# Scratch storage for the node work of windows that the kept groups finish late, in a one-layer GNN kernel with a manual schedule

A Trainium2 kernel in Tile, reviewed for correctness before it was run.

## The reference

~~~python
import numpy as np
import jax
import jax.numpy as jnp
def _softmax(x, axis=-1):
    return jax.nn.softmax(x, axis=axis)
def _gelu(x):
    return jax.nn.gelu(x, approximate=True)
def _silu(x):
    return jax.nn.silu(x)
def _sigmoid(x):
    return jax.nn.sigmoid(x)
def _layernorm(x, axis=-1, eps=1e-05):
    m = jnp.mean(x, axis=axis, keepdims=True)
    v = jnp.var(x, axis=axis, keepdims=True)
    return (x - m) / jnp.sqrt(v + eps)
def _scatter_add(tgt, idx, src, axis=0):
    return tgt.at[idx].add(src)
def _segment_sum(src, seg, n):
    return jax.ops.segment_sum(src, seg, n)
kernel_name = 'mk_gnn_preln_d1_gnn_r8_3109e3'
def setup_inputs(seed: int=0):
    np.random.seed(seed)
    _w = jnp.asarray
    def _rec_inputs():
        import jax
        import jax.numpy as jnp
        _gk = jax.random.key(seed)
        x = -0.0003713 + 1 * jax.random.normal(jax.random.fold_in(_gk, 1), (6250, 256), jnp.float32)
        _s = jax.random.randint(jax.random.fold_in(_gk, 2), (100000,), 0, 6250, jnp.int32)
        _d = jax.random.randint(jax.random.fold_in(_gk, 3), (100000,), 0, 6250, jnp.int32)
        _loop = jnp.arange(6250, dtype=jnp.int32)
        src = jnp.concatenate([_s, _d, _loop])
        dst = jnp.concatenate([_d, _s, _loop])
        _o = jnp.argsort(dst, stable=True)
        src = src[_o]
        dst = dst[_o]
        edge_attr_65 = 0.000166551 + 1.00014 * jax.random.normal(jax.random.fold_in(_gk, 11), (206250, 65), jnp.float32)
        return (x, src, dst, edge_attr_65)
    x, src, dst, edge_attr_65 = _rec_inputs()
    def _L0_gnn_setup():
        import jax, jax.numpy as jnp
        import numpy as np
        N_NODES = 6250
        N_EDGES = 100000
        D = 256
        F_EDGE = 64
        LN_EPS = 1e-05
        key = jax.random.key(seed)
        ks = jax.random.split(key, 12)
        s = 0.05
        return {'x': jax.random.normal(ks[0], (N_NODES, D), jnp.float32), 'edge_index': jax.random.randint(ks[1], (2, N_EDGES), 0, N_NODES, jnp.int64), 'edge_attr': jax.random.normal(ks[2], (N_EDGES, F_EDGE + 1), jnp.float32), 'W_e1': jax.random.normal(ks[3], (D, F_EDGE), jnp.float32) * s, 'b_e1': jnp.zeros((D,), jnp.float32), 'W_e2': jax.random.normal(ks[4], (D, D), jnp.float32) * s, 'b_e2': jnp.zeros((D,), jnp.float32), 'W_le': jax.random.normal(ks[5], (D, D), jnp.float32) * s, 'b_le': jnp.zeros((D,), jnp.float32), 'W_g1': jax.random.normal(ks[6], (D, D), jnp.float32) * s, 'b_g1': jnp.zeros((D,), jnp.float32), 'ln_g': jnp.ones((D,), jnp.float32), 'ln_b': jnp.zeros((D,), jnp.float32), 'W_g2': jax.random.normal(ks[7], (D, D), jnp.float32) * s, 'b_g2': jnp.zeros((D,), jnp.float32)}
    _L0_gnn_all = _L0_gnn_setup()
    _L0_gnn_in = {k: v for k, v in _L0_gnn_all.items() if k in ('W_e1', 'b_e1', 'W_e2', 'b_e2', 'W_le', 'b_le', 'W_g1', 'b_g1', 'ln_g', 'ln_b', 'W_g2', 'b_g2')}
    del _L0_gnn_all
    return {'x': x, 'src': src, 'dst': dst, 'edge_attr_65': edge_attr_65, 'L0_gnn_W_e1': _L0_gnn_in['W_e1'], 'L0_gnn_b_e1': _L0_gnn_in['b_e1'], 'L0_gnn_W_e2': _L0_gnn_in['W_e2'], 'L0_gnn_b_e2': _L0_gnn_in['b_e2'], 'L0_gnn_W_le': _L0_gnn_in['W_le'], 'L0_gnn_b_le': _L0_gnn_in['b_le'], 'L0_gnn_W_g1': _L0_gnn_in['W_g1'], 'L0_gnn_b_g1': _L0_gnn_in['b_g1'], 'L0_gnn_ln_g': _L0_gnn_in['ln_g'], 'L0_gnn_ln_b': _L0_gnn_in['ln_b'], 'L0_gnn_W_g2': _L0_gnn_in['W_g2'], 'L0_gnn_b_g2': _L0_gnn_in['b_g2']}
def reference(x, src, dst, edge_attr_65, L0_gnn_W_e1, L0_gnn_b_e1, L0_gnn_W_e2, L0_gnn_b_e2, L0_gnn_W_le, L0_gnn_b_le, L0_gnn_W_g1, L0_gnn_b_g1, L0_gnn_ln_g, L0_gnn_ln_b, L0_gnn_W_g2, L0_gnn_b_g2):
    import jax
    import jax.numpy as jnp
    def _L0_gnn_ref(x, edge_index, edge_attr, W_e1, b_e1, W_e2, b_e2, W_le, b_le, W_g1, b_g1, ln_g, ln_b, W_g2, b_g2):
        import jax, jax.numpy as jnp
        import numpy as np
        N_NODES = 6250
        N_EDGES = 100000
        D = 256
        F_EDGE = 64
        LN_EPS = 1e-05
        polarity = jnp.clip(edge_attr[:, 0:1], 0.0, 1.0)
        raw = edge_attr[:, 1:]
        e = jax.nn.relu(raw @ W_e1.T + b_e1) @ W_e2.T + b_e2
        gated = e * (polarity + 0.01)
        edge_emb = gated @ W_le.T + b_le
        src, dst = (edge_index[0], edge_index[1])
        msg = jax.nn.relu(x[src] + edge_emb)
        aggr = jax.ops.segment_sum(msg, dst, num_segments=x.shape[0])
        h = (x + aggr) @ W_g1.T + b_g1
        mu = jnp.mean(h, axis=-1, keepdims=True)
        var = jnp.mean(jnp.square(h - mu), axis=-1, keepdims=True)
        hn = (h - mu) * jax.lax.rsqrt(var + LN_EPS) * ln_g + ln_b
        return jax.nn.relu(hn) @ W_g2.T + b_g2
    edge_index = jnp.stack([src, dst])
    h = jnp.maximum(_layernorm(x, axis=-1), 0.0)
    x = x + _L0_gnn_ref(h, edge_index, edge_attr_65, L0_gnn_W_e1, L0_gnn_b_e1, L0_gnn_W_e2, L0_gnn_b_e2, L0_gnn_W_le, L0_gnn_b_le, L0_gnn_W_g1, L0_gnn_b_g1, L0_gnn_ln_g, L0_gnn_ln_b, L0_gnn_W_g2, L0_gnn_b_g2)
    return x
_drawn_inputs = setup_inputs
def setup_inputs(seed=0):
    import zlib
    import numpy as np
    out = dict(_drawn_inputs(seed))
    spreads = {'L0_gnn_b_e1': (0.0, 2.0),
     'L0_gnn_b_e2': (0.0, 0.445),
     'L0_gnn_b_le': (0.0, 0.1),
     'L0_gnn_b_g1': (0.0, 2.0),
     'L0_gnn_ln_g': (1.0, 0.2),
     'L0_gnn_ln_b': (0.0, 0.1),
     'L0_gnn_b_g2': (0.0, 0.1)}
    factors = {'edge_attr_65': 4.079, 'L0_gnn_W_e1': 4.893}
    for name, (base, spread) in spreads.items():
        noise = np.random.default_rng([zlib.crc32(name.encode()), seed]).standard_normal(out[name].shape)
        drawn = base * np.exp(spread * noise) if base else spread * noise
        out[name] = jnp.asarray(drawn.astype(out[name].dtype))
    for name, factor in factors.items():
        out[name] = (out[name] * factor).astype(out[name].dtype)
    return out
~~~

## The kernel before

This version deadlocked:

~~~text
DeadlockException: Deadlock detected!
Tile xt3_11823 (needed by I-11824, InstDMACopy from kernel.py::185) is waiting for a slot of tag 'xt3' (without tag= or offset=, a tile's tag is its name) of pool 'nd' (bufs=3); all of that tag's slots are held by xt3_11592, xt3_11806, xt3_11809.
If the tiles on a line above must be live at the same time, raise bufs= for their tag or give some of them another tag.
  line 1060, in kernel: with tile.TileContext(nc) as tc:
~~~

Parts that the change does not touch are left out, as marked.

~~~python
from collections import deque
from contextlib import ExitStack
import concourse.bass as bass
import concourse.tile as tile
from concourse import mybir
from concourse.masks import make_identity, make_lower_triangular
from concourse._compat import with_exitstack
F32 = mybir.dt.float32
I32 = mybir.dt.int32
AF = mybir.ActivationFunctionType
ALU = mybir.AluOpType
AX = mybir.AxisListType
PSUM = bass.MemoryType.PSUM
DRAM = bass.MemoryType.DRAM
P = 128
N = 6250
D = 256
F = 64
E = 206250
EPS = 1e-5
NW = -(-N // P)
S = 4
L = 6
W = 32
GE = S * L * P
NF = E // GE
NB = NF * L + 1
NT = NB * S
NG = NF + 1
NP = -(-NB // 2)
FAR = NG - 2
MARGIN = 768
DEG = E // N
LEAD = 22
BANKS = 7
RAW = 4
HG = 16 + RAW
KEPT = 2 * L * 2
EVERY = 24
SEEDS = 2
FEW = 6
QUIET = (0, 1)
TURN = 1
CH = 4
AHEAD = 10
CLEAR = 4
# ... lines 47 to 72 left out
def gnn_kernel(ctx: ExitStack, tc: tile.TileContext, x, src_c, dst_c, dst_r, pol_c, raw_t, w_e1t, w_e2,
               w_let, w_g1t, w_g2t, vec_c, row_v, x_t, out):
    nc = tc.nc
    const = ctx.enter_context(tc.tile_pool(name="const", bufs=1))
    dram = ctx.enter_context(tc.tile_pool(name="dram", bufs=1, space=DRAM))
    hb_d = dram.tile([N, D], F32, name="hb_d")
    st_d = dram.tile([NW, 2, P], F32, name="st_d")
    sum_d = dram.tile([N + W, 2, D], F32, name="sum_d")
    zero_d = dram.tile([P, 2, D], F32, name="zero_d")
    def load(name, shape, src, eng):
        t = const.tile(shape, src.dtype, name=name)
# ... lines 84 to 87 left out
    ident = const.tile([P, P], F32, name="ident")
    eps_t = const.tile([P, 1], F32, name="eps_t")
    zero_c = const.tile([P, 1], F32, name="zero_c")
    we1_s = const.tile([P, D], F32, name="we1_s")
    wc_s = const.tile([P, 2, D], F32, name="wc_s")
    bc_s = const.tile([P, 2, D], F32, name="bc_s")
    src_s = const.tile([P, NT], I32, name="src_s")
    pol_s = const.tile([P, NT], F32, name="pol_s")
    rel = const.tile([P, NT], F32, name="rel")
    base_b = const.tile([P, NG, S], F32, name="base_b")
    rowid = const.tile([P, NG], F32, name="rowid")
    rs_s = const.tile([P, NW], F32, name="rs_s")
    nm_s = const.tile([P, NW], F32, name="nm_s")
    iota_w = const.tile([P, W], F32, name="iota_w")
    iota_p = const.tile([P, P], F32, name="iota_p")
    mid = const.tile([P, NG], F32, name="mid")
    ones = const.tile([P, P], F32, name="ones")
    bad_i = const.tile([1, 1], I32, name="bad_i")
    def behind(ins, other):
        if other is not None:
            tc.add_manual_dep(ins.ins, other.ins.name, mybir.DependencyInfo(
# ... lines 109 to 113 left out
    def row_stats(pool, p, t, row_of, mv=None):
        if mv is None:
            mv = pool.tile([P, t, 2], F32, name=f"mv{t}")
        for i in range(t):
            st = pool.tile([P, 6], F32, name="st")
# ... lines 119 to 124 left out
    def finish_nodes(nd, ps, w, n):
        r = w * P
        def turn(a, pool=nd, name="aT"):
# ... lines 128 to 131 left out
            aT = pool.tile([P, 2, P], F32, name=name)
            if n == P:
                ps.read(nc.scalar.activation(aT, pt[:, 0, :].rearrange("p (c n) -> p c n", c=2), AF.Copy))
            else:
                for c in range(2):
                    nc.scalar.activation(aT[:, c, :n], pt[:, 0, c * P:c * P + n], AF.Copy)
            return aT
        def first(aT, bias_by_pe=False):
# ... lines 140 to 146 left out
            hs = nd.tile([P, D], F32, name="hs")
            if bias_by_pe:
                hb = ph[:, 0, :]
            else:
                hb = hs
                ps.read(nc.vector.tensor_add(hs[:n], ph[:n, 0, :], bg1_b[:n]))
            mv = row_stats(nd, n, 1, lambda i: hb[:n])
            rs = nd.tile([P, 1], F32, name="rs1")
            one_over_std(rs[:n], mv, n)
            nc.vector.tensor_scalar(hs[:n], hb[:n], mv[:n, 0, 0:1], rs[:n], op0=ALU.subtract, op1=ALU.mult)
            return hs
        def second(hs):
# ... lines 159 to 162 left out
            nT = nd.tile([P, 2, P], F32, name="nT")
# ... lines 164 to 168 left out
        def third(nT, xt):
# ... lines 170 to 176 left out
            ot = nd.tile([P, D], F32, name="ot")
            ps.read(nc.vector.tensor_add(ot[:n], po[:n, 0, :], xt[:n]))
            for i, (a, b) in enumerate(spread_out(n)):
                eng = nc.scalar if i else nc.sync
                eng.dma_start(out=out[bass.ds(r + a, b - a), :], in_=ot[a:b])
        def load_x():
            xt = nd.tile([P, D], F32, name="xt3")
# ... lines 184 to 189 left out
    NU = 2 * NB
    fast = ExitStack()
    fast.enter_context(tc.manual_schedule())
    with fast:
        big = ExitStack()
        ld = big.enter_context(tc.tile_pool(name="ld", bufs=2))
        sel_p = big.enter_context(tc.tile_pool(name="sel", bufs=1))
        e1_p = big.enter_context(tc.tile_pool(name="e1", bufs=1))
        msg_p = big.enter_context(tc.tile_pool(name="msg", bufs=1))
        hx_p = big.enter_context(tc.tile_pool(name="hx", bufs=1))
        psz = big.enter_context(tc.tile_pool(name="psz", bufs=1, space=PSUM))
        psd = big.enter_context(tc.tile_pool(name="psd", bufs=1, space=PSUM))
        raw, fours, sel, e1, hg, msg, ms = {}, {}, {}, {}, {}, {}, {}
        pd = psd.tile([P, 2, D], F32, name="pd")
        features = [e1_p.tile([P, 2, 512], F32, name=f"e1{i}") for i in range(8)]
        evictions = {}
        places = [hx_p.tile([P, 2, D], F32, name=f"hx{i}") for i in range(RAW)]
        kept = [msg_p.tile([P, 2, D], F32, name=f"msg{i}") for i in range(KEPT)]
        select_in = [sel_p.tile([P, L * S, W], F32, name=f"sel{i}") for i in range(3)]
        users, formerly = {}, {}
        class Bank:
            def __init__(self, tile):
                self.tile, self.held, self.whole, self.last = tile, False, False, 0
                self.reader = self.writer = None
        class Banks:
            def __init__(self):
                self.all = [Bank(psz.tile([P, 2, D], F32, name=f"pz{i}")) for i in range(BANKS)]
# ... lines 217 to 238 left out
        def load_pair(q):
# ... lines 240 to 242 left out
            if k == 0:
                fours[t] = ld.tile([P, 2, 512], F32, name="raw")
# ... lines 245 to 249 left out
        def first_layer(q):
# ... lines 251 to 256 left out
            for c in range(2):
                for s in range(len(bs)):
                    bank[s, c] = k = ps.take(True)
                    k.held = True
                    olds[s, c] = k.reader
                    k.before = k.writer if k.reader is not None else None
                for s, b in enumerate(bs):
                    z[c] = nc.tensor.matmul(bank[s, c].tile.rearrange("p a b -> p (a b)"),
# ... lines 265 to 268 left out
                    if s == 0:
                        for other in range(1, len(bs)):
                            behind(z[c], olds[other, c])
            for c in range(2):
                for s, b in enumerate(bs):
                    pe = bank[s, c].tile.rearrange("p a b -> p (a b)")
                    if s == 1 and (c == 1 or q > FEW):
                        a = nc.vector.tensor_scalar(e1[b][:, c, :], pe, be1_s[:, c:c + 1], 0.0, op0=ALU.add,
                                                    op1=ALU.max)
                    else:
                        a = nc.scalar.activation(e1[b][:, c, :], pe, AF.Relu, bias=be1_s[:, c:c + 1])
                    behind(a, z[c])
# ... lines 281 to 284 left out
                    ps.touch(bank[s, c])
            raw.pop(q)
        def plain(u):
            return u < LEAD and u % 3 == 1
        def products_of(u, bank, seeded):
# ... lines 290 to 296 left out
            if v == 1:
                e1.pop(b)
        def edge_part(u):
            if u in seeds:
# ... lines 301 to 304 left out
            products_of(u, bank, False)
            msg[u] = kept[u]
            if plain(u):
                a = nc.scalar.activation(msg[u], bank.tile, AF.Copy)
            else:
                a = nc.vector.tensor_add(msg[u], bank.tile, bc_s)
            apart_from(a, before)
# ... lines 312 to 314 left out
        def seed(u):
            if KEPT <= u < NU and u not in seeds:
                bank = ps.take(True, True)
                bank.held = True
# ... lines 319 to 352 left out
        warm = const.tile([P, 1], F32, name="warm")
# ... lines 354 to 357 left out
        src_0 = const.tile([P, 2 * RAW], I32, name="src_0")
        mv_0 = const.tile([P, 2 * RAW, 2], F32, name="mv_0")
        rs_0 = const.tile([P, 2 * RAW], F32, name="rs_0")
        nm_0 = const.tile([P, 2 * RAW], F32, name="nm_0")
# ... lines 362 to 364 left out
        w0 = early.enter_context(tc.tile_pool(name="w0", bufs=1))
        wle_s = w0.tile([P, 2, D], F32, name="wle_s")
        nc.sync.dma_start(out=wle_s, in_=vec(w_let))
        we2_s = w0.tile([P, 2, D], F32, name="we2_s")
# ... lines 369 to 372 left out
        p32 = const.tile([P, 1], F32, name="p32")
# ... lines 374 to 383 left out
        dst_f = w0.tile([P, NT], F32, name="dst_f")
        be2_b = w0.tile([P, 2, P], F32, name="be2_b")
        with tc.tile_pool(name="p1", bufs=4) as p1, tc.tile_pool(name="p1x", bufs=11) as p1x:
            parts = list(chunks())
            xts, mvs = {}, {}
            units = iter(range(LEAD))
            def load_rows(k, halves=1):
                if k < len(parts):
                    t0, p, t = parts[k]
                    xts[k] = p1x.tile([P, CH, D], F32, name="xt")
# ... lines 394 to 397 left out
            def stats(k, i0, i1):
                t0, p, t = parts[k]
                if i0 == 0:
                    mvs[k] = p1.tile([P, CH, 2], F32, name="mvx")
# ... lines 402 to 406 left out
            def nodes_out(k):
# ... lines 408 to 410 left out
                nc.vector.scalar_tensor_tensor(nm, mvs[k][:p, :t, 0], -1.0, rs, op0=ALU.mult, op1=ALU.mult)
                xt = xts.pop(k)
                for i in range(t):
                    nc.scalar.activation(xt[:p, i, :], xt[:p, i, :], AF.Relu, bias=nm_s[:p, t0 + i:t0 + i + 1],
                                         scale=rs_s[:p, t0 + i:t0 + i + 1])
                hb = p1.tile([P, CH, D], F32, name="hb")
# ... lines 417 to 420 left out
            def product():
                for k in range(2):
# ... lines 423 to 426 left out
                    if k:
                        nc.scalar.activation(wc_s[:, k, :], pw[:, 0, :], AF.Copy)
                    else:
                        nc.vector.tensor_copy(wc_s[:, k, :], pw[:, 0, :])
            def offset():
# ... lines 432 to 438 left out
            rows_b = const.tile([P, 3, D], F32, name="rows_b")
# ... lines 440 to 451 left out
            lists = {3: (src_s, src_c), 9: (dst_f.bitcast(I32), dst_c), 11: (pol_s, pol_c)}
            for k in range(len(parts) + 1):
                last = len(parts) - 1
                if k < last - 1:
                    stats(k, 0, 2)
# ... lines 457 to 468 left out
                if k < last:
                    stats(k, 2 if k < last - 1 else 0, CH)
                    root(k)
                if k == 0:
# ... lines 473 to 496 left out
        wg1_s = const.tile([P, 2, D], F32, name="wg1_s")
        wg2_s = const.tile([P, 2, D], F32, name="wg2_s")
# ... lines 499 to 513 left out
        def stats_out():
# ... lines 515 to 517 left out
            st_s = w0.tile([NW, 2, P], F32, name="st_s")
# ... lines 519 to 528 left out
        far = w0.tile([P, 2, NG], F32, name="far")
        ends = w0.tile([P, 4], F32, name="ends")
        bad = w0.tile([P, 4], F32, name="bad")
        bad4 = w0.tile([4, 1], F32, name="bad4")
        apart = w0.tile([P, FAR * S], F32, name="apart")
# ... lines 534 to 554 left out
            nc.vector.tensor_scalar(bad[:, 2:3], ends[:, 2:3], float(GE // 2 + MARGIN), None, op0=ALU.is_gt)
            nc.vector.tensor_scalar(bad[:, 3:4], ends[:, 3:4], float(W), None, op0=ALU.is_lt)
        def count():
            pq = ps()
            nc.tensor.matmul(pq[:4, 0, 0:1], bad, ones[:, 0:1], start=True, stop=True)
            nc.vector.tensor_copy(bad4, pq[:4, 0, 0:1])
        def total():
            pq = ps()
            nc.tensor.matmul(pq[:1, 0, 0:1], bad4, ones[0:4, 0:1], start=True, stop=True)
            nc.vector.tensor_copy(bad_i, pq[:1, 0, 0:1])
        with tc.tile_pool(name="hg", bufs=1) as hg_p, tc.tile_pool(name="ms", bufs=4) as ms_p, \
                tc.tile_pool(name="sel2", bufs=6) as sel2_p, tc.tile_pool(name="ab", bufs=2) as ab_p, \
                tc.tile_pool(name="nh", bufs=2) as nh, tc.tile_pool(name="nd", bufs=3) as nd, \
                tc.tile_pool(name="nk", bufs=1) as nk:
            base_i = nk.tile([1, NG * S], I32, name="base_i")
            zrow = nk.tile([P, D], F32, name="zrow")
            free = deque((hg_p.tile([P, 2, D], F32, name=f"hg{i}"), ()) for i in range(RAW, HG))
            fetched = RAW
            order = list(range(KEPT, NU))
            beside = {}
            for r in range(RAW, KEPT):
                i = KEPT + EVERY * (r - RAW + 1)
                beside[i] = r
                order.insert(order.index(i), r)
            order = deque(order)
            acc = {}
            done = {}
            made = KEPT
            summed = KEPT // 4
            def gathers():
                while free and order:
                    u = order.popleft()
                    hg[u], formerly[u] = free.popleft()
                    for i in range(2):
                        g = nc.gpsimd.indirect_dma_start(
                            out=hg[u][:, i, :], out_offset=None, in_=hb_d,
                            in_offset=bass.IndirectOffsetOnAxis(ap=src_s[:, 2 * u + i:2 * u + i + 1], axis=0))
                        apart_from(g, *formerly[u])
            def select(g):
                return [(g, lambda k=k: rows_of_blocks(g, k)) for k in range(0, len(blocks_of(g)), 2)]
            def rows_of_blocks(g, k):
                t = (g * L + k) * S
                n = min(2, len(blocks_of(g)) - k) * S
                if k == 0:
                    sel[g] = select_in[g % 2 if g >= KEPT // (2 * L) else 2]
                nc.vector.scalar_tensor_tensor(
                    sel[g][:, k * S:k * S + n, :], iota_w.rearrange("p (o w) -> p o w", o=1).to_broadcast([P, n, W]),
                    zero_c, rel[:, t:t + n].rearrange("p (t o) -> p t o", o=1).to_broadcast([P, n, W]), op0=ALU.add,
                    op1=ALU.is_equal)
            def piece():
                due_now = [s for s in steps if s[0] <= now][:1]
                if due_now:
                    steps.remove(due_now[0])
                    due_now[0][1]()
                elif rest:
                    rest.popleft()[1]()
            def whole(u):
                bank = seeds.pop(u)
                for i in range(2):
                    product = nc.vector.scalar_tensor_tensor(
                        hg[u][:, i, :], bank.tile[:, i, :], pol_s[:, 2 * u + i:2 * u + i + 1], hg[u][:, i, :],
                        op0=ALU.mult, op1=ALU.add)
                    apart_from(product, *formerly[u])
                    users.setdefault(u, []).append(product)
                    if u == NU - 1:
                        nc.scalar.activation(hg[u][:, i, :], hg[u][:, i, :], AF.Relu)
                bank.reader = product
                bank.held = False
                ps.touch(bank)
                if u < NU - 1:
                    done[u] = product, nc.scalar.activation(hg[u], hg[u], AF.Relu)
                    apart_from(done[u][1], *formerly[u])
                    users[u].append(done[u][1])
            def whole_kept(u):
                m = msg[u]
                if u < RAW:
                    nc.vector.tensor_add(hg[u], hg[u], ble_b.rearrange("p (o d) -> p o d", o=1).to_broadcast([P, 2, D]))
                if plain(u):
                    nc.vector.tensor_add(m, m, bc_s)
                for i in range(2):
                    nc.vector.scalar_tensor_tensor(m[:, i, :], m[:, i, :], pol_s[:, 2 * u + i:2 * u + i + 1],
                                                   hg[u][:, i, :], op0=ALU.mult, op1=ALU.add)
                nc.scalar.activation(m, m, AF.Relu)
                free.append((hg[u], ()))
                hg[u] = m
                u += 1
                if u % (2 * L) == 0:
                    g = u // (2 * L) - 1
                    rest.extend(select(g))
                    ready.append(g)
            def add_up(b, newest=()):
                g = group_of(b)
                k = b - g * L
                early = g < KEPT // (2 * L)
                if k == 0:
                    acc[g] = ps()[:, 0, :] if early or g == NG - 1 else pd[:, g % 2, :]
                    for s in [s for s in rest if s[0] == g or early and s[0] < KEPT // (2 * L)]:
                        rest.remove(s)
                        s[1]()
                for j in range(S):
                    m = hg[2 * b + j // 2]
                    z = nc.tensor.matmul(acc[g][j * W:(j + 1) * W, :], sel[g][:, k * S + j, :], m[:, j % 2, :],
                                         start=k == 0, stop=b == blocks_of(g)[-1])
                    if j == 0:
                        for other in newest:
                            behind(z, other)
                for u in (2 * b, 2 * b + 1):
                    if early:
                        hg.pop(u)
                    else:
                        free.append((hg.pop(u), users.pop(u, ())))
                        formerly.pop(u, None)
                return g if b == blocks_of(g)[-1] else None
            def keep(g):
                if g is not None:
                    ms[g] = ms_p.tile([P, D], F32, name="ms")
                    if g != NG - 2:
                        nc.scalar.activation(ms[g], acc.pop(g), AF.Copy)
                    else:
                        nc.vector.tensor_copy(ms[g], acc.pop(g))
                    sel.pop(g)
                    if g < FAR:
                        soon(1, lambda: rows_out(g, 0))
                        soon(2, lambda: rows_out(g, 1))
                    for w in range(NW):
                        if groups_of(w)[0] == g + CLEAR:
                            soon(6, lambda w=w: clear(w))
                        if w in left and g in left[w]:
                            left[w].remove(g)
                            if not left[w]:
                                far_work(w)
                        elif groups_of(w)[-1] == g:
                            late.pop(w)()
                        elif groups_of(w)[-1] == g + 1 == FAR:
                            late[w] = node_work(w)
            def add_pairs(last=False):
                nonlocal summed
                whole_groups = []
                pairs = 0
                while summed + pairs < NP and min(4 * (summed + pairs) + 4, NU) < made + last:
                    pairs += 1
                for g in ready:
                    for b in blocks_of(g):
                        whole_groups.append(add_up(b))
                    keep(g)
                    whole_groups.pop()
                ready.clear()
                for _ in range(pairs):
                    newest = done.get(4 * summed + 3, ())
                    for b in (2 * summed, 2 * summed + 1):
                        if b < NB:
                            whole_groups.append(add_up(b, newest))
                            newest = ()
                            if b % L == 0 and group_of(b) + 1 < NG:
                                rest.extend(select(group_of(b) + 1))
                    summed += 1
                for g in whole_groups:
                    keep(g)
            todo = {}
            now = 0
            late = {}
            steps = deque()
            rest = deque()
            ready = []
            left = {w: set(groups_of(w)) for w in range(NW) if groups_of(w)[-1] < FAR}
            ending = {-2: [], -1: []}
            moves = {}
            firsts = {}
            def soon(n, fn):
                moves.setdefault(now + n, []).append(fn)
            def clear(w):
                if groups_of(w)[-1] < FAR:
                    wide = "(q r) i d -> q (r i d)"
                    nc.sync.dma_start(out=sum_d[w * P:(w + 1) * P].rearrange(wide, q=16),
                                      in_=zero_d.rearrange(wide, q=16))
            def rows_out(g, k):
                if k == 0:
                    _, firsts[g] = nc.values_load_multi_w_load_instructions(
                        base_i[0:1, g * S:(g + 1) * S], engines=[mybir.EngineType.SP], min_val=0, max_val=N,
                        skip_runtime_bounds_check_because="a row of a node")
                for i in range(2):
                    j = 2 * k + i
                    nc.sync.dma_start(out=sum_d[bass.ds(firsts[g][j], W), i, :], in_=ms[g][j * W:(j + 1) * W, :])
            def far_work(w):
                box = {}
                turn, first, second, third, load_x, offset = finish_nodes(nd, ps, w, P)
                def h_of_x():
                    box["xt"] = load_x()
                    box["h"] = nh.tile([P, 2, P], F32, name="stb").rearrange("p a b -> p (a b)")
                def load():
                    nc.scalar.activation(box["h"], box["xt"], AF.Relu, bias=nm_s[:, w:w + 1], scale=rs_s[:, w:w + 1])
                    box["ab"] = ab_p.tile([P, 2, D], F32, name="ab")
                    nc.sync.dma_start(out=box["ab"], in_=sum_d[w * P:(w + 1) * P])
                def add(i):
                    nc.vector.tensor_add(box["h"], box["h"], box["ab"][:, i, :])
                def turned():
                    box["hT"] = turn(box["h"], nh, "hT")
                    at(now + 3, one)
                def one():
                    box["hs"] = first(box["hT"])
                    at(now + 5, two)
                def two():
                    box["nT"] = second(box["hs"])
                    at(now + 4, lambda: third(box["nT"], box["xt"]))
                soon(1, h_of_x)
                soon(4, load)
                steps.extend((now + 6, lambda i=i: add(i)) for i in range(2))
                steps.append((now + 7, lambda: offset(box["xt"])))
                at(now + 9, turned)
            def at(u, fn):
                todo.setdefault(max(u, now), deque()).append(fn)
            def node_work(w, spread_now=False):
                n = min(P, N - w * P)
                gs = groups_of(w)
                box = {}
                far_apart = (3, 5, 4) if gs[-1] < NG - 3 else (2, 3, 2)
                turn, first, second, third, load_x, offset = finish_nodes(nd, ps, w, n)
                def spread():
                    box["xt"] = load_x()
                    box["hT"] = nh.tile([P, 2, P], F32, name="hT")
                    nc.sync.dma_start(out=box["hT"][:, :, :n], in_=x_t[:, :, w * P:w * P + n])
                    st = nh.tile([P, 2, P], F32, name="stb")
                    nc.sync.dma_start(out=st, in_=st_d[w:w + 1].to_broadcast([P, 2, P]))
                    box["st"] = st
                    box["sel2"] = []
                    for g in gs:
                        s2 = sel2_p.tile([P, P], F32, name="s2")
                        nc.vector.tensor_scalar(s2, iota_p, rowid[:, g:g + 1], float(-w * P), op0=ALU.subtract,
                                                op1=ALU.is_equal)
                        box["sel2"].append(s2)
                    steps.extend((now + 3, lambda i=i, c=c: ready(i, c)) for i in range(2) for c in range(2))
                    steps.append((now + 3, lambda: offset(box["xt"])))
                def ready(i, c):
                    hT, st = box["hT"], box["st"]
                    nc.vector.scalar_tensor_tensor(hT[:, c, :n], hT[:, c, :n], zero_c, st[:, i, :n], op0=ALU.add,
                                                   op1=(ALU.mult, ALU.add)[i])
                def sums_of(part):
                    for c in range(2):
                        if part[0] == gs[0]:
                            box["pa", c] = ps()[:, 0, :n]
                        for g in part:
                            nc.tensor.matmul(box["pa", c], ms[g][:, c * P:(c + 1) * P],
                                             box["sel2"][gs.index(g)][:, :n], start=g == gs[0], stop=g == gs[-1])
                def halves_out():
                    hT = box["hT"]
                    for c in range(2):
                        nc.vector.scalar_tensor_tensor(hT[:, c, :n], hT[:, c, :n], 0.0, box["pa", c], op0=ALU.max,
                                                       op1=ALU.add)
                def rows_of():
                    hT = box["hT"]
                    pa = ps()
                    for c in range(2):
                        for i, g in enumerate(gs):
                            nc.tensor.matmul(pa[:, c, :n], ms[g][:, c * P:(c + 1) * P], box["sel2"][i][:, :n],
                                             start=i == 0, stop=i == len(gs) - 1)
                    nc.vector.scalar_tensor_tensor(hT[:, :, :n], hT[:, :, :n], 0.0, pa[:, :, :n], op0=ALU.max,
                                                   op1=ALU.add)
                    if gs[-1] < NG - 2:
                        at(now + far_apart[0], one)
                def one():
                    box["hs"] = first(box["hT"], gs[-1] >= NG - 2)
                    if gs[-1] < NG - 2:
                        at(now + far_apart[1], two)
                def two():
                    box["nT"] = second(box["hs"])
                    if gs[-1] < NG - 2:
                        at(now + far_apart[2], three)
                def three():
                    third(box["nT"], box["xt"])
                if spread_now:
                    spread()
                else:
                    at(now + 2, spread)
                if gs[-1] < NG - 2:
                    return lambda: at(now + 2, rows_of)
                ending[gs[-1] - NG].append((sums_of, halves_out, rows_of, one, two, three, gs))
                return lambda: None
            def due():
                fns = todo.pop(now, deque())
                if fns and not (by_two(now // 4) and now % 8 in QUIET):
                    fns.popleft()()
                if fns:
                    todo.setdefault(now + 1, deque()).extendleft(reversed(fns))
            gathers()
            sums = add_pairs
            def strips():
                rows_of_edges()
                rest.extend(select(KEPT // (2 * L)))
            for i, fn in ((0, first_rows), (1, strips), (5, row_numbers), (6, stats_out),
                          (8, node_weights)):
                at(LEAD + i, fn)
            now = LEAD
            for w in range(NW):
                if groups_of(w)[0] < CLEAR:
                    soon(8, lambda w=w: clear(w))
            for i, fn in enumerate((by_group(0, ALU.max), by_group(1, ALU.min), by_row(0, ALU.max), by_row(1, ALU.min),
                                    strips_apart, verdict, count, total)):
                at(LEAD + 22 + 5 * i, fn)
            flag = None
            for u in range(LEAD, NU):
                now = u
                def between():
                    nonlocal made
                    seed(u + SEEDS)
                    piece()
                    if KEPT <= u < NU - 1:
                        whole(u)
                        made += 1
                    r = u - LEAD if u < LEAD + RAW else beside.get(u - 1)
                    if r is not None:
                        whole_kept(r)
                forward(u, between)
                gathers()
                due()
                for fn in moves.pop(now, []):
                    fn()
                if len(rest) > 3:
                    piece()
                if u == NU - 24:
# ... lines 874 to 878 left out
            while todo:
                now = min(todo)
                for fn in todo.pop(now):
                    fn()
            assert not moves
# ... lines 884 to 911 left out
def any_order(tc, dram, v):
    nc = tc.nc
    acc_d = dram.tile([N + P, D], F32, name="acc_d")
# ... lines 915 to 917 left out
    T = 2 * S
    with tc.tile_pool(name="sc", bufs=1) as sc, tc.tile_pool(name="sk", bufs=2) as sk, \
            tc.tile_pool(name="sp1", bufs=1, space=PSUM) as sp1, tc.tile_pool(name="sp2", bufs=2, space=PSUM) as sp2:
        tri = sc.tile([P, P], F32, name="tri")
        make_lower_triangular(nc, tri, 1.0, diag=True)
        spare = sc.tile([P, 1], F32, name="spare")
        nc.gpsimd.iota(spare, pattern=[[0, 1]], base=N, channel_multiplier=1, allow_small_or_imprecise_dtypes=True)
        zero = sc.tile([P, D], F32, name="zero")
        nc.vector.memset(zero, 0.0)
        full = N // P
        nc.sync.dma_start(out=acc_d[N:N + P, :], in_=zero)
        def start(w, n):
            xt = sk.tile([P, D], F32, name="x_a")
            nc.sync.dma_start(out=xt[:n], in_=x[bass.ds(w * P, n), :])
            mv = v["row_stats"](sk, n, 1, lambda i: xt[:n])
            rs = sk.tile([P, 1], F32, name="rs_a")
# ... lines 934 to 940 left out
        def pair(t, k):
            q = t * 2 + k
            raw = sk.tile([P, 512], F32, name="raw_a")
            nc.sync.dma_start(out=raw, in_=raw_t[bass.ds(t, 1), :, k, :].rearrange("o p n -> p (o n)"))
            src = sk.tile([P, T], I32, name="src_a")
            nc.sync.dma_start(out=src, in_=src_c[:, bass.ds(q * T, T)])
            pol = sk.tile([P, T], F32, name="pol_a")
# ... lines 948 to 950 left out
            dst_i = sk.tile([P, T], I32, name="dst_a")
            nc.sync.dma_start(out=dst_i, in_=dst_c[:, bass.ds(q * T, T)])
            dst = sk.tile([P, T], F32, name="dstf_a")
            nc.vector.tensor_copy(dst, dst_i)
            dms = sk.tile([P, T], F32, name="dms_a")
            nc.vector.tensor_scalar(dms, dst, spare, None, op0=ALU.subtract)
            row_i = sk.tile([P, T * P], I32, name="row_a")
            nc.sync.dma_start(out=row_i, in_=dst_r[bass.ds(q, 1), :].to_broadcast([P, T * P]))
            row = sk.tile([P, T * P], F32, name="rowf_a")
            nc.vector.tensor_copy(row, row_i)
            e1 = sk.tile([P, 2, 2, 512], F32, name="e1_a")
            for s in range(2):
                for c in range(2):
                    pe = sp1.tile([P, 512], F32, name="pe_a")
# ... lines 965 to 967 left out
            for t in range(T):
                s, k = divmod(t, S)
                hg = sk.tile([P, D], F32, name="hg_a")
                nc.gpsimd.indirect_dma_start(out=hg, out_offset=None, in_=hb_d,
                                             in_offset=bass.IndirectOffsetOnAxis(ap=src[:, t:t + 1], axis=0))
                same = sk.tile([P, P], F32, name="same_a")
                cnt = sk.tile([P, 1], F32, name="cnt_a")
                nc.vector.scalar_tensor_tensor(same, row[:, t * P:(t + 1) * P], dst[:, t:t + 1], tri,
                                               op0=ALU.is_equal, op1=ALU.mult, accum_out=cnt)
                to = sk.tile([P, 1], F32, name="to_a")
                nc.vector.scalar_tensor_tensor(to, cnt, 1.0, dms[:, t:t + 1], op0=ALU.is_equal, op1=ALU.mult)
                idx = sk.tile([P, 1], I32, name="idx_a")
                nc.vector.tensor_scalar(idx, to, spare, None, op0=ALU.add)
                pz = sp2.tile([P, D], F32, name="pz_a")
                for c in range(2):
                    nc.tensor.matmul(pz, e1[:, s, c, k * P:(k + 1) * P], wc_s[:, c, :], start=c == 0, stop=c == 1)
                z = sk.tile([P, D], F32, name="z_a")
# ... lines 985 to 987 left out
                pd = sp2.tile([P, D], F32, name="pd_a")
                nc.tensor.matmul(pd, same, z, start=True, stop=True)
                m = sk.tile([P, D], F32, name="m_a")
# ... lines 991 to 996 left out
        class Fresh:
            def __call__(self):
                return sp1.tile([P, 1, D], F32, name="ps_a")
# ... lines 1000 to 1002 left out
        def nodes(w, n):
            ac = sk.tile([P, D], F32, name="ac_a")
# ... lines 1005 to 1012 left out
def kernel(x, src, dst, edge_attr_65, L0_gnn_W_e1, L0_gnn_b_e1, L0_gnn_W_e2, L0_gnn_b_e2, L0_gnn_W_le, L0_gnn_b_le,
# ... lines 1014 to 1019 left out
    def padded(a, n, fill):
        a = np.asarray(a)
        p = np.full((n,) + a.shape[1:], fill, a.dtype)
        p[:a.shape[0]] = a
        return p
    def tiles(a, fill):
        a = padded(a, NT * P, fill)
        a = a.reshape((NT, P) + a.shape[1:])
        o = np.empty_like(a)
        n = NF * L * S
        o[:n] = np.swapaxes(a[:n].reshape((NF, S, L) + a.shape[1:]), 1, 2).reshape(o[:n].shape)
        o[n:] = a[n:]
        return o
    def cols(v):
        return laid(np.asarray(v).reshape(2, P).T)
    def edge_cols(a, fill):
        return laid(padded(tiles(a, fill), NP * 2 * S, fill).T)
    attr = np.asarray(edge_attr_65)
    raw = padded(tiles(attr[:, 1:], 0), NP * 2 * S, 0).reshape(NP, 2, S * P, F)
    ins = {
        "x": laid(x),
        "src_c": edge_cols(src, 0),
        "dst_c": edge_cols(dst, N),
        "dst_r": padded(tiles(dst, N), NP * 2 * S, N).reshape(NP, 2 * S * P),
        "pol_c": edge_cols(attr[:, 0], 0),
        "raw_t": laid(raw.transpose(0, 1, 3, 2).reshape(NP // 2, 2, P, S * P).transpose(0, 2, 1, 3)),
        "w_e1t": laid(np.tile(np.asarray(L0_gnn_W_e1).T, (2, 1))),
# ... lines 1047 to 1056 left out
    args = [nc.dram_tensor(k, a.shape, mybir.dt.from_np(a.dtype), kind="ExternalInput").ap()
            for k, a in arrays.items()]
    args.append(nc.dram_tensor("out_0_dram", (N, D), F32, kind="ExternalOutput").ap())
# ... lines 1060 to 1064 left out
~~~

## The change

The messages of the first two groups are kept in `kept` and summed late, beside the regular stream, so the windows they complete need node scratch at the same moment as a regular window, and the `xt3` slots of `nd` run out. Once a kept group has been summed, its twelve `[P, 2, D]` message tiles are dead. The change wraps those tiles in a small `Spare` allocator and passes it to `far_work` in place of `nd`, `nh` and `ab_p`. The late windows then take no pool slots, and the regular windows keep the pools to themselves.

~~~diff
--- before.py
+++ after.py
@@ -681,9 +681,13 @@
                             soon(6, lambda w=w: clear(w))
                         if w in left and g in left[w]:
                             left[w].remove(g)
                             if not left[w]:
-                                far_work(w)
+                                if g < KEPT // (2 * L):
+                                    spare = Spare(kept[2 * L * g:2 * L * (g + 1)])
+                                    far_work(w, spare, spare, spare)
+                                else:
+                                    far_work(w)
                         elif groups_of(w)[-1] == g:
                             late.pop(w)()
                         elif groups_of(w)[-1] == g + 1 == FAR:
                             late[w] = node_work(w)
@@ -734,9 +738,17 @@
                         skip_runtime_bounds_check_because="a row of a node")
                 for i in range(2):
                     j = 2 * k + i
                     nc.sync.dma_start(out=sum_d[bass.ds(firsts[g][j], W), i, :], in_=ms[g][j * W:(j + 1) * W, :])
-            def far_work(w):
+            class Spare:
+                def __init__(self, tiles):
+                    self.tiles = list(tiles)
+                def tile(self, shape, dtype, name):
+                    t = self.tiles.pop().rearrange("p a b -> p (a b)")
+                    if len(shape) == 2:
+                        return t[:, :shape[1]]
+                    return t[:, :shape[1] * shape[2]].rearrange("p (a b) -> p a b", a=shape[1])
+            def far_work(w, nd=nd, nh=nh, ab_p=ab_p):
                 box = {}
                 turn, first, second, third, load_x, offset = finish_nodes(nd, ps, w, P)
                 def h_of_x():
                     box["xt"] = load_x()
~~~

## The check

The check is the build for the chip, then a run in the instruction-level simulator with its race detector on. The run must end, and the outputs must be finite and agree with the reference within bounds. The ways it can end:

A. it passes
B. a data race: two accesses to the same memory (SBUF, PSUM or DRAM) that nothing orders, a PSUM bank conflict among them
C. a semaphore race: a wait that different increments can meet, or an increment or clear that is not ordered with a wait and can change what the wait sees
D. deadlock or hang: instructions wait on each other for ever, whether the build finds the cycle, the simulator stops, or the run times out
E. NaN or inf turns up in an output or on the way
F. wrong values: finite, but they differ from the reference by more than the check allows
G. a read of memory that was never written or still holds another tile's data, or an access out of bounds
H. the build refuses the kernel: no space, an operand or instruction that the hardware rules do not allow, or a check of the builder such as low-precision accumulation
I. the chip stops the program with an error

## The review, before the run

**Slots and the old deadlock.** The old message shows `xt3_11806` and `xt3_11809` three ids apart, then `xt3_11823`. That fits two `h_of_x` calls back to back, followed by a regular window's `rows_out` and `h_of_x` in the same `moves` list. With the two late windows off `nd`, only `xt3_11592` and the regular window hold slots there, out of 3. A regular window starts about every 4224/3072·12 ≈ 16.5 units and holds `xt3` for a little over 20, so three slots suffice. Dependencies on the `kept` tiles point backward in code order, so they add no cycle.

**Tiles per `Spare`.** One `far_work` takes `xt3`, `stb`, `ab`, `hT`, `hs`, `mv1`, `st`, `rs1`, `nT` and `ot`. That is 10 of 12, so `pop()` does not run dry. The largest request is `[P, 2, D]`, exactly 512 columns. The two- and three-dimensional views are plain slices and splits of one row. Safe.

**Old readers of the kept tiles.** `add_up(6)` to `add_up(11)`, the blocks of group 1, read them on TensorE before `keep(1)` runs. The new writes are to the same tiles and are ordered behind those reads. All bytes were written as messages, so there is no uninitialised read.

**How many windows share one group's tiles.** This place deserves the least trust. The allocator is built inside `for w in range(NW)`: `spare = Spare(kept[2 * L * g:2 * L * (g + 1)])`. Each window gets a fresh list over the same twelve tiles.
- Group 1 holds edges 3072 to 6143, about nodes 93 to 186 at `DEG` = 33. Node 128 is near edge 4224, so both window 0 and window 1 need group 1.
- `summed` starts at `KEPT // 4`, so groups 2 and 3 are summed first.
- `whole_kept(11)` readies group 0 at u = 24 + 24·8 + 1 = 217. `whole_kept(23)` readies group 1 at u = 24 + 24·20 + 1 = 505.
- At `keep(1)` both `left[0]` and `left[1]` become empty in the same loop. The adjacent `xt3` ids in the old message confirm this.

Both windows therefore get `kept[12:24]` and pop in the same order, with their steps interleaved:
- `soon(1, h_of_x)`: window 0 loads x[0:128] into `kept[23]`, then window 1 loads x[128:256] over it.
- `soon(4, load)`: window 0 normalises window 1's rows with its own `nm_s`/`rs_s` into `kept[22]`, and window 1 overwrites that. `kept[21]` takes `sum_d[0:128]`, then `sum_d[128:256]`.
- `steps`: four `add` calls hit `kept[22]`, leaving h₁ + 2·aggr₁ where h₁ + aggr₁ is due. `offset` is applied to `kept[23]` twice.
- `turned`, `one` and `two` alternate through `due()`, which runs one function per unit, so `hT`, `hs` and `nT` are shared as well.
- `third` adds `kept[23]` (window 1's x) and stores to `out` rows 0–127 for window 0 and rows 128–255 for window 1.

Rows 0–127 come out as window 1's data, and rows 128–255 come from a doubled aggregate. That is 256 of 6250 rows, with errors of order one; no tolerance should admit it.

**Race or value fault.** Every access goes through the same tracked tile. The second load waits for the first, and each read sees the last write in code order. The accesses are ordered, but window 0's later reads come after window 1's writes. The race detector should have nothing to report here.

**DRAM sums.** `rows_out(1, 0)` and `rows_out(1, 1)` run at +1 and +2. The load of `sum_d` is at +4, after both in code order on the same tracked tile. Safe.

**Numerics.** The mixed data are finite, and the variance plus `EPS` stays positive. No NaN is expected.

**Python scope.** `Spare` and `far_work` are both defined before the main loop first calls `keep`. The default arguments leave the regular call unchanged.

Chances: A 3%, B 2%, C 1%, D 4%, E 1%, F 85%, G 1%, H 2%, I 1%.

Forecast: F

## The result

The version produced NaN or inf.

~~~text
NonfiniteError: sum_d_62 has 20480 nan elements, 31.25%
~~~

## The repair

A later version passed the same check. Against the failing version:

~~~diff
--- before.py
+++ after.py
@@ -286,19 +286,19 @@
             raw.pop(q)
         def plain(u):
             return u < LEAD and u % 3 == 1
         def products_of(u, bank, seeded):
             b, v = divmod(u, 2)
             for i in range(2):
                 k = (2 * v + i) * P
                 for c in range(2):
                     z = nc.tensor.matmul(bank.tile[:, i, :], e1[b][:, c, k:k + P], wc_s[:, c, :],
-                                         start=not seeded and i == c == 0, stop=c == 1, skip_group_check=True)
+                                         start=not seeded and i == c == 0, stop=c == 1, skip_group_check=seeded or i == 1)
             bank.writer = z
             if v == 1:
                 e1.pop(b)
         def edge_part(u):
             if u in seeds:
                 products_of(u, seeds[u], True)
                 return
             bank = ps.take(True)
             before = bank.reader
@@ -671,25 +671,25 @@
                     if g != NG - 2:
                         nc.scalar.activation(ms[g], acc.pop(g), AF.Copy)
                     else:
                         nc.vector.tensor_copy(ms[g], acc.pop(g))
                     sel.pop(g)
                     if g < FAR:
                         soon(1, lambda: rows_out(g, 0))
                         soon(2, lambda: rows_out(g, 1))
                     for w in range(NW):
-                        if groups_of(w)[0] == g + CLEAR:
+                        if groups_of(w)[0] == g + CLEAR and g >= KEPT // (2 * L):
                             soon(6, lambda w=w: clear(w))
                         if w in left and g in left[w]:
                             left[w].remove(g)
                             if not left[w]:
                                 if g < KEPT // (2 * L):
-                                    spare = Spare(kept[2 * L * g:2 * L * (g + 1)])
+                                    spare = Spare(kept[2 * L * w:2 * L * (w + 1)])
                                     far_work(w, spare, spare, spare)
                                 else:
                                     far_work(w)
                         elif groups_of(w)[-1] == g:
                             late.pop(w)()
                         elif groups_of(w)[-1] == g + 1 == FAR:
                             late[w] = node_work(w)
             def add_pairs(last=False):
                 nonlocal summed
@@ -754,31 +754,36 @@
                     box["xt"] = load_x()
                     box["h"] = nh.tile([P, 2, P], F32, name="stb").rearrange("p a b -> p (a b)")
                 def load():
                     nc.scalar.activation(box["h"], box["xt"], AF.Relu, bias=nm_s[:, w:w + 1], scale=rs_s[:, w:w + 1])
                     box["ab"] = ab_p.tile([P, 2, D], F32, name="ab")
                     nc.sync.dma_start(out=box["ab"], in_=sum_d[w * P:(w + 1) * P])
                 def add(i):
                     nc.vector.tensor_add(box["h"], box["h"], box["ab"][:, i, :])
                 def turned():
+                    at_last(box)
                     box["hT"] = turn(box["h"], nh, "hT")
                     at(now + 3, one)
                 def one():
                     box["hs"] = first(box["hT"])
                     at(now + 5, two)
                 def two():
                     box["nT"] = second(box["hs"])
                     at(now + 4, lambda: third(box["nT"], box["xt"]))
                 soon(1, h_of_x)
                 soon(4, load)
-                steps.extend((now + 6, lambda i=i: add(i)) for i in range(2))
-                steps.append((now + 7, lambda: offset(box["xt"])))
+                steps.extend((now + 6, lambda i=i: add(i), box) for i in range(2))
+                steps.append((now + 7, lambda: offset(box["xt"]), box))
                 at(now + 9, turned)
+            def at_last(box):
+                for s in [s for s in steps if s[2] is box]:
+                    steps.remove(s)
+                    s[1]()
             def at(u, fn):
                 todo.setdefault(max(u, now), deque()).append(fn)
             def node_work(w, spread_now=False):
                 n = min(P, N - w * P)
                 gs = groups_of(w)
                 box = {}
                 far_apart = (3, 5, 4) if gs[-1] < NG - 3 else (2, 3, 2)
                 turn, first, second, third, load_x, offset = finish_nodes(nd, ps, w, n)
                 def spread():
@@ -788,37 +793,42 @@
                     st = nh.tile([P, 2, P], F32, name="stb")
                     nc.sync.dma_start(out=st, in_=st_d[w:w + 1].to_broadcast([P, 2, P]))
                     box["st"] = st
                     box["sel2"] = []
                     for g in gs:
                         s2 = sel2_p.tile([P, P], F32, name="s2")
                         nc.vector.tensor_scalar(s2, iota_p, rowid[:, g:g + 1], float(-w * P), op0=ALU.subtract,
                                                 op1=ALU.is_equal)
                         box["sel2"].append(s2)
-                    steps.extend((now + 3, lambda i=i, c=c: ready(i, c)) for i in range(2) for c in range(2))
-                    steps.append((now + 3, lambda: offset(box["xt"])))
+                    steps.extend((now + 3, lambda i=i, c=c: ready(i, c), box) for i in range(2) for c in range(2))
+                    steps.append((now + 3, lambda: offset(box["xt"]), box))
                 def ready(i, c):
                     hT, st = box["hT"], box["st"]
                     nc.vector.scalar_tensor_tensor(hT[:, c, :n], hT[:, c, :n], zero_c, st[:, i, :n], op0=ALU.add,
                                                    op1=(ALU.mult, ALU.add)[i])
                 def sums_of(part):
                     for c in range(2):
                         if part[0] == gs[0]:
                             box["pa", c] = ps()[:, 0, :n]
+                            box["bank", c] = ps.now
+                            ps.now.held = True
                         for g in part:
                             nc.tensor.matmul(box["pa", c], ms[g][:, c * P:(c + 1) * P],
                                              box["sel2"][gs.index(g)][:, :n], start=g == gs[0], stop=g == gs[-1])
                 def halves_out():
+                    at_last(box)
                     hT = box["hT"]
                     for c in range(2):
                         nc.vector.scalar_tensor_tensor(hT[:, c, :n], hT[:, c, :n], 0.0, box["pa", c], op0=ALU.max,
                                                        op1=ALU.add)
+                        box["bank", c].held = False
                 def rows_of():
+                    at_last(box)
                     hT = box["hT"]
                     pa = ps()
                     for c in range(2):
                         for i, g in enumerate(gs):
                             nc.tensor.matmul(pa[:, c, :n], ms[g][:, c * P:(c + 1) * P], box["sel2"][i][:, :n],
                                              start=i == 0, stop=i == len(gs) - 1)
                     nc.vector.scalar_tensor_tensor(hT[:, :, :n], hT[:, :, :n], 0.0, pa[:, :, :n], op0=ALU.max,
                                                    op1=ALU.add)
                     if gs[-1] < NG - 2:
@@ -851,19 +861,19 @@
             sums = add_pairs
             def strips():
                 rows_of_edges()
                 rest.extend(select(KEPT // (2 * L)))
             for i, fn in ((0, first_rows), (1, strips), (5, row_numbers), (6, stats_out),
                           (8, node_weights)):
                 at(LEAD + i, fn)
             now = LEAD
             for w in range(NW):
-                if groups_of(w)[0] < CLEAR:
+                if groups_of(w)[0] < KEPT // (2 * L) + CLEAR:
                     soon(8, lambda w=w: clear(w))
             for i, fn in enumerate((by_group(0, ALU.max), by_group(1, ALU.min), by_row(0, ALU.max), by_row(1, ALU.min),
                                     strips_apart, verdict, count, total)):
                 at(LEAD + 22 + 5 * i, fn)
             flag = None
             for u in range(LEAD, NU):
                 now = u
                 def between():
                     nonlocal made
@@ -874,19 +884,19 @@
                         made += 1
                     r = u - LEAD if u < LEAD + RAW else beside.get(u - 1)
                     if r is not None:
                         whole_kept(r)
                 forward(u, between)
                 gathers()
                 due()
                 for fn in moves.pop(now, []):
                     fn()
-                if len(rest) > 3:
+                if len(rest) + len(steps) > 4:
                     piece()
                 if u == NU - 24:
                     for w in range(NW):
                         if groups_of(w)[-1] == NG - 1:
                             late[w] = node_work(w, True)
                 if u == LEAD + 60:
                     flag = nc.values_load(bad_i[0:1, 0:1], min_val=0, max_val=4 * P)
             while todo:
                 now = min(todo)
~~~

## Which parts matter

Each of these was run through the same check:

- the repair without its part at lines 295 to 295 (from `start=not seeded and i == c == 0, stop=c == 1, skip_group_check=True)`) of the failing version: passed the check
- the repair without its part at lines 811 to 816 (from `hT = box["hT"]`) of the failing version: passed the check
- the repair without its part at lines 680 to 686 (from `if groups_of(w)[0] == g + CLEAR:`) of the failing version: gave wrong values ("output 0 (6250, 256): relative error 1.776e-01 (under 2e-2 is asked for); farthest at (63, 209): -1.0994683504104614 for 5.064944267272949")
- only the part of the repair at lines 295 to 295 (from `start=not seeded and i == c == 0, stop=c == 1, skip_group_check=True)`) of the failing version: produced NaN or inf, as before
- only the part of the repair at lines 680 to 686 (from `if groups_of(w)[0] == g + CLEAR:`) of the failing version: produced NaN or inf, as before
- only the part of the repair at lines 763 to 776 (from `box["hT"] = turn(box["h"], nh, "hT")`) of the failing version: produced NaN or inf, as before

## Why

**Cause.** `sum_d` windows that start in group 4 or 5 are cleared long after they have been read. The lines responsible are these:

- `if groups_of(w)[0] == g + CLEAR:` followed by `soon(6, lambda w=w: clear(w))`, inside `keep(g)`.
- `if groups_of(w)[0] < CLEAR:`, which clears only first groups 0 to 3 at the start, at unit LEAD + 8 = 30.

With `CLEAR = 4`, first group 4 waits for `keep(0)` and first group 5 for `keep(1)`. Groups 0 and 1 are the kept groups and are summed late. `whole_kept(11)` makes group 0 ready at u = 24 + 24·8 + 1 = 217, and `whole_kept(23)` makes group 1 ready at u = 505. A clear for first group 4 would therefore come at about u = 223, and one for first group 5 at about u = 511, or later.

A window spans 128·33 = 4224 edges. With `MARGIN` on both sides, as `groups_of` presumably takes it, that is 5760 edges, under two groups of 3072, so it touches at most three groups. A window that starts in group 4 or 5 ends by group 7, whose last unit is 95. Its `far_work` reads `sum_d[w * P:(w + 1) * P]` near u = 100 at the latest. `groups_of` is left out above, so which window fails first is not settled.

**The count.** The tool's 20480 elements at 31.25% make 65536 in all, which is 128·2·256: one window load. `rows_out` writes strip j into plane j % 2, 32 rows at a time. A strip holds 768 edges, about 23.3 nodes, so strips in one plane start about 46.5 rows apart. The uncovered share is 1 − 32/46.5, about 31%. The NaNs are 80 of 256 row-planes: the gaps that only `clear` fills.

None of these lines is in the change. The previous version had them too, but it stopped in a deadlock first.

**What removes it.** The repair raises the starting test to `groups_of(w)[0] < KEPT // (2 * L) + CLEAR`. First groups 0 to 5 are then cleared at unit 30, before group 2, the first group summed, writes any rows. By the code that removes the NaN. No run isolates this line. The NaN persisted with only lines 295, 680–686 or 763–776, and it was gone when 680–686 alone was omitted.

The added `g >= KEPT // (2 * L)` in 680–686 drops the late clears, which have become redundant. No run tests it by itself.

**A second, independent fault.** `kept[2 * L * g:2 * L * (g + 1)]` gives windows 0 and 1 the same twelve tiles, because both complete at `keep(1)`. Indexing by `w` separates them. Without hunk 680–686 the kernel gave wrong values, farthest at (63, 209), a row of window 0. That hunk also holds the clear condition, so the run does not separate the two. By the code the late clears follow the reads, and the shared tiles are the likely cause.

**Not needed.** The repair passed without line 295, and it passed without 811–816. Whether the other `at_last`, bank-holding and `piece` edits are needed is not shown. The starting test plus the `w` index mend the two faults named here, but no run shows that they suffice alone. Nothing in the failing version keeps `turned` behind its window's `add` steps, which `piece` runs one per call, so with several windows in `steps` a late `add` is possible by the code; the `at_last` edit in `turned` guards against that.

## On a chip

By the code it would do harm: the gap rows of the affected windows would hold whatever was in that DRAM before, and `add` sums them into `h`, so the output rows at those gaps would be wrong wherever that was not zero. The shared tiles would spoil the rows of windows 0 and 1 as well. The NaN itself comes from the simulator's fill of unwritten memory; nothing shown says what the DRAM would contain on a chip.

## The review in hindsight

The review missed the first failure. The step that went wrong is "**DRAM sums.** `rows_out(1, 0)` and `rows_out(1, 1)` run at +1 and +2. The load of `sum_d` is at +4, after both in code order on the same tracked tile. Safe." It checked only group 1's own rows. It assumed that the rest of each window was initialised, and never asked who fills the rows between strips.

The numbers needed were already in the review: group 0 ready at u = 217, group 1 at u = 505. Putting them into `if groups_of(w)[0] == g + CLEAR:` places the clears for first groups 4 and 5 more than a hundred units after those windows are read. The strip arithmetic, 32 rows written in every 46.5 per plane, would have shown that an uncleared window has gaps. "No NaN is expected" looked only at the mixed tiles.

The shared `Spare` tiles it named are a real fault. With the NaN gone and hunk 680–686 left out, the run gave wrong values whose farthest element lies in window 0, as predicted. It ranked that fault as the first failure because it concentrated on the changed lines, although the earlier version had stopped in a deadlock and its simulated behaviour was not established.

## What to carry to other kernels

When work is reordered, recheck every action triggered by an index offset such as "clear the window that starts at g + 4". The offset is not a dependable lead time once the indices finish out of order. For a buffer filled by partial writes, find what initialises the gaps and compare its time with the first read. When a change removes a deadlock, review the unchanged code as well, since the deadlock may have hidden older faults.
